# A change to a kernel

A Trainium2 kernel in raw Bass. Each change is traced through the code before it is run; then its result is given, and at the end why.

## The inputs

From the reference program:

~~~python
kernel_name = 'mk_dlrm_tower_d1_rec_r8_5889e6'
~~~

The reference program's inputs, by name, type and shape:

~~~text
dense_ctx: float32 [512, 16]
ids: int32 [512, 32]
tbl_0: float32 [1250, 64]
tbl_1: float32 [1250, 64]
tbl_2: float32 [12500, 64]
tbl_3: float32 [1250, 64]
tbl_4: float32 [12500, 64]
tbl_5: float32 [1250, 64]
tbl_6: float32 [12500, 64]
tbl_7: float32 [1250, 64]
tbl_8: float32 [1000, 64]
tbl_9: float32 [12500, 64]
tbl_10: float32 [125000, 64]
tbl_11: float32 [1250, 64]
tbl_12: float32 [1250, 64]
tbl_13: float32 [12500, 64]
tbl_14: float32 [12500, 64]
tbl_15: float32 [125000, 64]
tbl_16: float32 [1250, 64]
tbl_17: float32 [1000, 64]
tbl_18: float32 [1250, 64]
tbl_19: float32 [125000, 64]
tbl_20: float32 [1250, 64]
tbl_21: float32 [1000, 64]
tbl_22: float32 [1250, 64]
tbl_23: float32 [12500, 64]
tbl_24: float32 [1250, 64]
tbl_25: float32 [1250, 64]
tbl_26: float32 [1250, 64]
tbl_27: float32 [1250, 64]
tbl_28: float32 [1250, 64]
tbl_29: float32 [1250, 64]
tbl_30: float32 [1250, 64]
tbl_31: float32 [1250, 64]
W_top1: float32 [272, 512]
b_top1: float32 [512]
W_top2: float32 [512, 256]
b_top2: float32 [256]
W_top3: float32 [256, 1]
L0_rec_kernel: float32 [64, 496, 64]
L0_rec_W: float32 [256, 496]
L0_rec_b: float32 [256]
~~~

## The kernel

This version passes the check below.

~~~python
from contextlib import ExitStack
import concourse.bass as bass
from concourse import mybir
F32 = mybir.dt.float32
U32 = mybir.dt.uint32
I32 = mybir.dt.int32
ALU = mybir.AluOpType
ACT = mybir.ActivationFunctionType
P = 128
BATCH = 512
FIELDS = 32
EMB = 64
D1 = 256
CTX = 16
H1, H2 = 512, 256
BT = BATCH // P
CHUNKS = FIELDS // 2
SET = 4
FIRST_FIELDS = [8, 17]
FIELD = FIRST_FIELDS + [f for f in range(FIELDS) if f not in FIRST_FIELDS]
V_ROWS = 125
PER = 8
IOTA = 10
OH_RING = 8
GROUP = []
for c in range(CHUNKS):
    across = [(c, False, [[(i, 2 * c), (i, 2 * c + 1)] for i in (2 * a, 2 * a + 1)]) for a in range(c)]
    within = [(c, True, [[(2 * a + 1, 2 * a), (2 * a + 2, 2 * a + 3)] for a in (c - 3, c - 1)])] if c % SET == SET - 1 else []
    at = (len(GROUP) + 1) % 2
    GROUP += across[:at] + within + across[at:]
GROUPS = len(GROUP)
NT = 2 * GROUPS
FIRST_GROUP = [min(g for g in range(GROUPS) if GROUP[g][0] == c) if c else 0 for c in range(CHUNKS)]
BLOCK, BLOCK_OF = [], []
for g, (_, within, tiles) in enumerate(GROUP):
    BLOCK_OF.append(len(BLOCK))
    if within:
        BLOCK.append(((2 * g + 1, (1, ), tiles[1][1][0]), (2 * g, (0, ), tiles[0][0][0])))
        BLOCK.append(((2 * g, (1, ), tiles[0][1][0]), (2 * g + 1, (0, ), tiles[1][0][0])))
    else:
        BLOCK.append(((2 * g, (0, 1), tiles[0][0][0]), (2 * g + 1, (0, 1), tiles[1][0][0])))
BLOCKS = len(BLOCK)
KS = 8
SLICES = BLOCKS // KS
MATRICES = [BLOCK[s * KS + k][half] for s in range(SLICES) for half in range(2) for k in range(KS)]
NM = len(MATRICES)
FIRST_CHUNK = [min(GROUP[g][0] for g in range(GROUPS) if BLOCK_OF[g] >= s * KS) for s in range(SLICES)]
COLS = 4
SLOTS = 16
WINS = -(-NT // (COLS * SLOTS))
REDUCES = NT // COLS
CTX_ROWS = 96
K_EARLY = 4
T_RING = 3
PROD_RING = 4
G_RING = 8
LEAD = 3
def pair_index(i, j):
    return i * FIELDS - i * (i + 1) // 2 + (j - i - 1)
def plan():
    steps, chunks = [], 0
    for g in range(GROUPS):
        while chunks < CHUNKS and (chunks < 2 or g >= FIRST_GROUP[chunks] - min(LEAD, (chunks - 1) // 2)):
            steps.append(("fill", chunks))
            chunks += 1
        steps.append(("group", g))
    return steps
def build(nc, ids, ids_t, iota, pick, tables, kern, w_pairs, b_int, ctx_rows, w_ctx_rows, w1, b1, w2, b2, w3, ident, selector, out):
    steps = plan()
    with ExitStack() as ctx:
        def sb(name, shape, dt=F32):
            return ctx.enter_context(nc.sbuf_tensor(name, shape, dt))
        def sem(name):
            return ctx.enter_context(nc.semaphore(name))
        ids_sb = sb("ids_sb", [P, BT, FIELDS], U32)
        ids_bc = sb("ids_bc", [V_ROWS, 2, BATCH], I32)
        iota_sb = sb("iota_sb", list(iota.shape))
        table_sb = sb("table_sb", [V_ROWS, 2, PER, EMB])
        one_hot = sb("one_hot", [V_ROWS, OH_RING, BATCH])
        gathered = sb("gathered", [P, G_RING, BT, 2 * EMB])
        x_sb = sb("x_sb", [P, CHUNKS, BATCH])
        own_sb = sb("own_sb", [P, CHUNKS // 2, BATCH])
        k_sb = sb("k_sb", [P, BLOCKS, P])
        prod = sb("prod", [P, PROD_RING, 2, BATCH])
        pair_sums = sb("pair_sums", [P, WINS, BATCH])
        ident_sb = sb("ident_sb", [P, P])
        sel_sb = sb("sel_sb", [P, 2 * 32 - 2])
        w_pairs_sb = sb("w_pairs_sb", [P, WINS, D1])
        ctx_sb = sb("ctx_sb", [P, BATCH])
        w_ctx_sb = sb("w_ctx_sb", [P, H1])
        w1_sb = sb("w1_sb", [P, D1 // P, H1])
        w2_sb = sb("w2_sb", [P, H1 // P, H2])
        w3_sb = sb("w3_sb", [P, H2 // P])
        b_int_sb = sb("b_int_sb", [P, D1 // P])
        b1_sb = sb("b1_sb", [P, H1 // P])
        b2_sb = sb("b2_sb", [P, H2 // P])
        y_sb = sb("y_sb", [P, BT])
        z_sb = own_sb[:, 0:2]
        h1_sb = prod[:, 0:2].rearrange("p a b n -> p (a b) n")
        h2_sb = prod[:, 2]
        t_ps = ctx.enter_context(nc.psum_tensor("t_ps", [P, T_RING, 2, BATCH], F32))
        tp_ps = ctx.enter_context(nc.psum_tensor("tp_ps", [P, BATCH], F32))
        sum_ps = ctx.enter_context(nc.psum_tensor("sum_ps", [P, BATCH], F32))
        z_ps = [tp_ps[:], t_ps[:, (GROUPS - 3) % T_RING, 1, :]]
        y_ps = t_ps[:, (GROUPS - 3) % T_RING, 0, 0:BT]
        h1_ps = [t_ps[:, g % T_RING, h, :] for g in (GROUPS - 2, GROUPS - 1) for h in range(2)]
        h2_ps = [sum_ps[:], tp_ps[:]]
        ids_in = sem("ids_in")
        small_in = sem("small_in")
        ident_in = sem("ident_in")
        late_in = sem("late_in")
        k_in = [sem(f"k_in{s}") for s in range(SLICES)]
        rows_in = [sem(f"rows_in{r}") for r in range(G_RING)]
        one_hot_ready = sem("one_hot_ready")
        one_hot_used = sem("one_hot_used")
        filled = sem("filled")
        x_ready = sem("x_ready")
        t_ready = sem("t_ready")
        prod_ready = sem("prod_ready")
        prod_used = sem("prod_used")
        window_kept = sem("window_kept")
        z_done = sem("z_done")
        z_kept_a = sem("z_kept_a")
        z_kept_v = sem("z_kept_v")
        h1_done = sem("h1_done")
        h1_kept_a = sem("h1_kept_a")
        h1_kept_v = sem("h1_kept_v")
        h2_done = sem("h2_done")
        h2_kept_a = sem("h2_kept_a")
        h2_kept_v = sem("h2_kept_v")
        y_done = sem("y_done")
        y_kept = sem("y_kept")
        stored = sem("stored")
        block = ctx.enter_context(nc.Block())
        LATE = [(w_pairs_sb[:], w_pairs), (w1_sb[:], w1[0:D1].rearrange("(k p) n -> p k n", p=P)),
                (w2_sb[:], w2.rearrange("(k p) n -> p k n", p=P)), (ctx_sb[0:CTX_ROWS], ctx_rows),
                (ctx_sb[CTX_ROWS:CTX_ROWS + CTX], ctx_rows[0:CTX]), (w_ctx_sb[0:CTX_ROWS], w_ctx_rows),
                (w_ctx_sb[CTX_ROWS:CTX_ROWS + CTX], w_ctx_rows[0:CTX]),
                (w3_sb[:], w3), (b_int_sb[:], b_int), (b1_sb[:], b1), (b2_sb[:], b2)]
        n_late = 16 * len(LATE)
        @block.sync
        def _(sp):
            sp.dma_start(ids_sb[:], ids.bitcast(U32).rearrange("(t p) f -> p t f", p=P)).then_inc(ids_in, 16)
            sp.dma_start(ident_sb[:], ident).then_inc(ident_in, 16)
            sp.dma_start(sel_sb[:], selector).then_inc(ident_in, 16)
            for s in range(SLICES):
                if s == K_EARLY:
                    for dst, src in LATE:
                        sp.dma_start(dst, src).then_inc(late_in, 16)
                if s >= K_EARLY:
                    sp.wait_ge(filled, max(1, FIRST_CHUNK[s] - 3))
                for half in range(2):
                    n = (2 * s + half) * KS * P
                    sp.dma_start(k_sb[half * EMB:(half + 1) * EMB, KS * s:KS * (s + 1), :].rearrange("p g m -> p (g m)"),
                                 kern[:, n:n + KS * P]).then_inc(k_in[s], 16)
            sp.wait_ge(y_kept, 1)
            sp.dma_start(out.rearrange("(p t) a -> p (t a)", t=BT), y_sb[:]).then_inc(stored, 16)
            sp.wait_ge(stored, 16)
        @block.gpsimd
        def _(pool):
            pool.wait_ge(ids_in, 16)
            for n in range(CHUNKS - 1):
                if n >= G_RING:
                    pool.wait_ge(filled, n - G_RING + 2)
                for f in range(2):
                    field = FIELD[2 * (n + 1) + f]
                    for t in range(BT):
                        pool.indirect_dma_start(
                            gathered[:, n % G_RING, t, f * EMB:(f + 1) * EMB], None, tables[field],
                            bass.IndirectOffsetOnAxis(ap=ids_sb[:, t, field:field + 1], axis=0),
                        ).then_inc(rows_in[n % G_RING], 16)
        @block.tensor
        def _(pe):
            def pick_rows():
                for r in range(PER):
                    for f in range(2):
                        pe.wait_ge(one_hot_ready, 2 * r + f + 1)
                        mm = pe.matmul(tp_ps[f * EMB:(f + 1) * EMB, :], table_sb[:, f, r, :],
                                       one_hot[:, (2 * r + f) % OH_RING, :], start=(r == 0), stop=(r == PER - 1))
                        mm.then_inc(filled if 2 * r + f == 2 * PER - 1 else one_hot_used, 1)
            def turn(c):
                n = c - 1
                if n == 0:
                    pe.wait_ge(ident_in, 32)
                pe.wait_ge(x_ready, 2 * c)
                pe.wait_ge(rows_in[n % G_RING], 2 * BT * 16 * (n // G_RING + 1))
                for t in range(BT):
                    mm = pe.transpose(tp_ps[:, t * P:(t + 1) * P], gathered[:, n % G_RING, t], ident_sb[:])
                mm.then_inc(filled, 1)
            def products(g):
                c, within, tiles = GROUP[g]
                k = BLOCK_OF[g]
                for s in range(SLICES):
                    if k <= s * KS < k + 1 + within:
                        pe.wait_ge(k_in[s], 32)
                if g >= T_RING:
                    pe.wait_ge(prod_ready, g - T_RING + 1)
                if g == FIRST_GROUP[c]:
                    pe.wait_ge(x_ready, 2 * (c + 1))
                t = t_ps[:, g % T_RING]
                low, high = slice(0, EMB), slice(EMB, P)
                if not within:
                    a = tiles[0][0][0] // 2
                    pe.matmul(t[:, 0, :], k_sb[low, k, :], x_sb[low, a, :], start=True, stop=True)
                    pe.matmul(t[:, 1, :], k_sb[high, k, :], x_sb[high, a, :], start=True, stop=True).then_inc(t_ready, 1)
                    return
                a = c - SET + 1
                pe.matmul(t[low, 0, :], k_sb[high, k, low], x_sb[high, a, :], start=True, stop=True)
                pe.matmul(t[high, 1, :], k_sb[low, k, high], x_sb[low, a + 3, :], start=True, stop=True)
                reduce((g - 3) // 2)
                pe.matmul(t[low, 1, :], k_sb[high, k + 1, low], x_sb[high, a + 2, :], start=True, stop=True)
                pe.matmul(t[high, 0, :], k_sb[low, k + 1, high], x_sb[low, a + 1, :], start=True,
                          stop=True).then_inc(t_ready, 1)
            def reduce(q):
                if q < 0:
                    return
                w, k = q // SLOTS, q % SLOTS
                pe.wait_ge(prod_ready, 2 * q + 2)
                if k == 0 and w >= 1:
                    pe.wait_ge(window_kept, w)
                for j in range(COLS):
                    t = COLS * q + j
                    mm = pe.matmul(sum_ps[32 * j:32 * j + 32, :], sel_sb[:, 30 - 2 * k:62 - 2 * k],
                                   prod[:, (t // 2) % PROD_RING, t % 2, :], start=(k == 0),
                                   stop=(k == SLOTS - 1 or q == REDUCES - 1), tile_position=(0, 32 * j))
                mm.then_inc(prod_used, 1)
            def z_of(m, wins):
                for w in wins:
                    mm = pe.matmul(z_ps[m], w_pairs_sb[:, w, m * P:(m + 1) * P], pair_sums[:, w, :],
                                   start=(w == 0), stop=(w == WINS - 1))
                return mm
            for kind, n in steps:
                if kind == "fill":
                    if n:
                        turn(n)
                    else:
                        pick_rows()
                else:
                    products(n)
                    if n % 2 == 1 and not GROUP[n][1]:
                        reduce((n - 3) // 2)
            pe.wait_ge(late_in, n_late)
            pe.wait_ge(window_kept, WINS - 1)
            z_of(0, range(WINS - 1))
            pe.wait_ge(prod_ready, GROUPS - 2)
            z_of(1, range(WINS - 1))
            reduce(REDUCES - 1)
            for n in range(H1 // P):
                rows = slice(32 * n, 32 * n + CTX)
                pe.matmul(h1_ps[n], w_ctx_sb[rows, n * P:(n + 1) * P], ctx_sb[rows, :], start=True, stop=False)
            pe.wait_ge(window_kept, WINS)
            for m in range(2):
                z_of(m, [WINS - 1]).then_inc(z_done, 1)
            for m in range(2):
                pe.wait_ge((z_kept_a, z_kept_v)[m], 1)
                for n in range(H1 // P):
                    mm = pe.matmul(h1_ps[n], w1_sb[:, m, n * P:(n + 1) * P], z_sb[:, m, :], start=False, stop=(m == 1))
                    if m == 1:
                        mm.then_inc(h1_done, 1)
            for m in range(H1 // P):
                pe.wait_ge((h1_kept_a, h1_kept_v)[m % 2], m // 2 + 1)
                for n in range(H2 // P):
                    mm = pe.matmul(h2_ps[n], w2_sb[:, m, n * P:(n + 1) * P], h1_sb[:, m, :], start=(m == 0),
                                   stop=(m == H1 // P - 1))
                    if m == H1 // P - 1:
                        mm.then_inc(h2_done, 1)
            pe.wait_ge(h2_kept_a, 1)
            pe.wait_ge(h2_kept_v, 1)
            for t in range(BT):
                for m in range(H2 // P):
                    mm = pe.matmul(y_ps[:, t:t + 1], h2_sb[:, m, t::BT], w3_sb[:, m:m + 1], start=(m == 0),
                                   stop=(m == H2 // P - 1))
            mm.then_inc(y_done, 1)
        @block.scalar
        def _(act):
            for f in range(2):
                field = FIRST_FIELDS[f]
                act.dma_start(ids_bc[:, f, :], ids_t[field:field + 1, :].broadcast_to([V_ROWS, BATCH])).then_inc(small_in, 16)
                act.dma_start(table_sb[:, f].rearrange("p r e -> p (r e)"),
                              tables[field].rearrange("(p r) e -> p (r e)", r=PER)).then_inc(small_in, 16)
            act.dma_start(iota_sb[:], iota).then_inc(small_in, 16)
            def keep_window(w):
                act.wait_ge(prod_used, min(SLOTS * (w + 1), REDUCES))
                act.copy(pair_sums[:, w, :], sum_ps[:]).then_inc(window_kept, 1)
            for kind, n in steps:
                if kind == "fill":
                    act.wait_ge(filled, n + 1)
                    act.copy(x_sb[:, n, :], tp_ps[:]).then_inc(x_ready, 1)
                    rows = slice(n % 2 * EMB, (n % 2 + 1) * EMB)
                    act.copy(own_sb[rows, n // 2, :], tp_ps[rows, :]).then_inc(x_ready, 1)
                elif n % 2 == 1 and n >= 3 and (n - 3) // 2 % SLOTS == SLOTS - 1:
                    keep_window((n - 3) // 2 // SLOTS)
            keep_window(WINS - 1)
            act.wait_ge(late_in, n_late)
            act.wait_ge(z_done, 1)
            act.activation(z_sb[:, 0, :], z_ps[0], ACT.Identity, bias=b_int_sb[:, 0:1]).then_inc(z_kept_a, 1)
            for m in (0, 2):
                act.wait_ge(h1_done, m + 1)
                act.activation(h1_sb[:, m, :], h1_ps[m], ACT.Relu, bias=b1_sb[:, m:m + 1]).then_inc(h1_kept_a, 1)
            act.wait_ge(h2_done, 1)
            act.activation(h2_sb[:, 0, :], h2_ps[0], ACT.Relu, bias=b2_sb[:, 0:1]).then_inc(h2_kept_a, 1)
            act.wait_ge(y_done, 1)
            act.copy(y_sb[:], y_ps).then_inc(y_kept, 1)
        @block.vector
        def _(dve):
            dve.wait_ge(small_in, 80)
            for n in range(2 * PER):
                r, f = n // 2, n % 2
                if n >= OH_RING:
                    dve.wait_ge(one_hot_used, n - OH_RING + 1)
                dve.tensor_scalar(one_hot[:, n % OH_RING, :], ids_bc[:, f, :], iota_sb[:, IOTA + r:IOTA + r + 1], None,
                                  ALU.is_equal).then_inc(one_hot_ready, 1)
            for g in range(GROUPS):
                c, within, _ = GROUP[g]
                dve.wait_ge(t_ready, g + 1)
                if g >= PROD_RING:
                    dve.wait_ge(prod_used, (g - PROD_RING) // 2 + 1)
                if within:
                    s = c // SET * (SET // 2)
                    dve.wait_ge(x_ready, 2 * (c + 1))
                    q = own_sb[:, s:s + 2, :]
                else:
                    dve.wait_ge(x_ready, 2 * c + 1)
                    q = x_sb[:, c:c + 1, :].broadcast_to([P, 2, BATCH])
                dve.tensor_tensor(prod[:, g % PROD_RING], t_ps[:, g % T_RING], q, ALU.mult).then_inc(prod_ready, 1)
            dve.wait_ge(late_in, n_late)
            dve.wait_ge(z_done, 2)
            dve.tensor_scalar(z_sb[:, 1, :], z_ps[1], b_int_sb[:, 1:2], None, ALU.add).then_inc(z_kept_v, 1)
            for m in (1, 3):
                dve.wait_ge(h1_done, m + 1)
                dve.tensor_scalar(h1_sb[:, m, :], h1_ps[m], b1_sb[:, m:m + 1], 0.0, ALU.add, ALU.max).then_inc(h1_kept_v, 1)
            dve.wait_ge(h2_done, 2)
            dve.tensor_scalar(h2_sb[:, 1, :], h2_ps[1], b2_sb[:, 1:2], 0.0, ALU.add, ALU.max).then_inc(h2_kept_v, 1)
def kernel(**inputs):
    import numpy as np
    import concourse.bacc as bacc
    from concourse.bass_utils import run_bass_kernel_spmd
    kern = np.asarray(inputs["L0_rec_kernel"])
    w = np.asarray(inputs["L0_rec_W"])
    matrices = np.zeros((EMB, NM, 2, EMB), kern.dtype)
    for m, (t, halves, i) in enumerate(MATRICES):
        for h in halves:
            _, j = GROUP[t // 2][2][t % 2][h]
            a, b = FIELD[i], FIELD[j]
            pair = pair_index(min(a, b), max(a, b))
            matrices[:, m, h, :] = kern[:, pair, :].T if a < b else kern[:, pair, :]
    w_pairs = np.zeros((P, WINS, D1), w.dtype)
    for t in range(NT):
        for h in range(2):
            a, b = sorted(FIELD[i] for i in GROUP[t // 2][2][t % 2][h])
            q, k = t // COLS, t // COLS % SLOTS
            w_pairs[32 * (t % COLS) + 2 * k + h, q // SLOTS, :] = w[:, pair_index(a, b)]
    def three_times(rows):
        out = np.zeros((CTX_ROWS, rows.shape[1]), rows.dtype)
        for k in range(3):
            out[32 * k:32 * k + CTX] = rows
        return out
    selector = np.zeros((P, 62), np.float32)
    selector[0:EMB, 30] = 1
    selector[EMB:P, 31] = 1
    row_numbers = [np.arange(V_ROWS)[:, None] * per + np.arange(per) for per in (10, 8)]
    pick = np.zeros((P, 3 * EMB), np.float32)
    pick[np.arange(P), EMB + np.arange(P) % EMB] = 1
    arrays = {
        "ids_t": np.asarray(inputs["ids"]).T,
        "iota": np.concatenate(row_numbers, axis=1).astype(np.float32),
        "pick": pick,
        "ids": np.asarray(inputs["ids"]),
        **{f"tbl_{f}": np.asarray(inputs[f"tbl_{f}"]) for f in range(FIELDS)},
        "kern": matrices.reshape(EMB, NM * P),
        "w_pairs": w_pairs,
        "b_int": np.asarray(inputs["L0_rec_b"]).reshape(-1, P).T,
        "ctx_rows": three_times(np.asarray(inputs["dense_ctx"]).T),
        "w_ctx_rows": three_times(np.asarray(inputs["W_top1"])[D1:]),
        "w1": np.asarray(inputs["W_top1"]),
        "b1": np.asarray(inputs["b_top1"]).reshape(-1, P).T,
        "w2": np.asarray(inputs["W_top2"]),
        "b2": np.asarray(inputs["b_top2"]).reshape(-1, P).T,
        "w3": np.asarray(inputs["W_top3"]).reshape(-1, P).T,
        "ident": np.eye(P, dtype=np.float32),
        "selector": selector,
    }
    nc = bacc.Bacc("TRN2", target_bir_lowering=False, num_devices=1)
    arrays = {f"in_{name}": np.ascontiguousarray(a) for name, a in arrays.items()}
    aps = {name[3:]: nc.dram_tensor(name, a.shape, mybir.dt.from_np(a.dtype), kind="ExternalInput").ap()
           for name, a in arrays.items()}
    tables = [aps.pop(f"tbl_{f}") for f in range(FIELDS)]
    out = nc.dram_tensor("out_y", (BATCH, 1), F32, kind="ExternalOutput").ap()
    build(nc, tables=tables, out=out, **aps)
    return run_bass_kernel_spmd(nc, [arrays], core_ids=[0]).results[0]["out_y"]
~~~

## The check

Each version is built for the chip and then run in the instruction-level simulator with its race detector on. The run must end, and the outputs must be finite and agree with the reference within bounds. A version can fail by a data race, a semaphore race, a deadlock, NaN or inf, wrong values, a read of memory that it has not written, or a refusal by the build. The simulator fills memory that was never written with NaN and refuses most reads of bytes that still belong to an earlier tile. The race detector takes semaphore waits and drains, with what follows from them, as order. Queue order serves between TensorE's matmuls and transposes, except in the row-tile case below; on another engine it does not order a compute instruction's write after an earlier compute instruction's read, whatever the distance. It also counts as data races, when nothing orders them, two engines on one PSUM bank and 32-partition quadrant, reads included; two matmuls from different row tiles of one tiling mode into one bank and quadrant; and two Pool instructions in which different Q7 cores both read or both write the same 16 partitions, the cores being counted from each operand's start partition. A wait on an engine's compute instruction covers its earlier compute instructions. Most reads of SBUF or PSUM bytes last written under another tensor's name are refused, padding included.

## Change 1, to the kernel above

~~~diff
--- before.py
+++ after.py
@@ -55,6 +55,7 @@
 PROD_RING = 4
 G_RING = 8
 LEAD = 3
+HALF = BATCH // 2
 def pair_index(i, j):
     return i * FIELDS - i * (i + 1) // 2 + (j - i - 1)
 def plan():
@@ -91,10 +92,11 @@
         w1_sb = sb("w1_sb", [P, D1 // P, H1])
         w2_sb = sb("w2_sb", [P, H1 // P, H2])
         w3_sb = sb("w3_sb", [P, H2 // P])
+        w3_wide = sb("w3_wide", [P, H2 // P, 32])
         b_int_sb = sb("b_int_sb", [P, D1 // P])
         b1_sb = sb("b1_sb", [P, H1 // P])
         b2_sb = sb("b2_sb", [P, H2 // P])
-        y_sb = sb("y_sb", [P, BT])
+        y_sb = sb("y_sb", [P, P])
         z_sb = own_sb[:, 0:2]
         h1_sb = prod[:, 0:2].rearrange("p a b n -> p (a b) n")
         h2_sb = prod[:, 2]
@@ -102,13 +104,15 @@
         tp_ps = ctx.enter_context(nc.psum_tensor("tp_ps", [P, BATCH], F32))
         sum_ps = ctx.enter_context(nc.psum_tensor("sum_ps", [P, BATCH], F32))
         z_ps = [tp_ps[:], t_ps[:, (GROUPS - 3) % T_RING, 1, :]]
-        y_ps = t_ps[:, (GROUPS - 3) % T_RING, 0, 0:BT]
+        y_ps = t_ps[:, (GROUPS - 3) % T_RING, 0, 0:P]
         h1_ps = [t_ps[:, g % T_RING, h, :] for g in (GROUPS - 2, GROUPS - 1) for h in range(2)]
-        h2_ps = [sum_ps[:], tp_ps[:]]
+        h2_ps = [[bank[:, 0:HALF] for bank in banks] for banks in ((sum_ps, tp_ps), h1_ps[0:2])]
         ids_in = sem("ids_in")
         small_in = sem("small_in")
         ident_in = sem("ident_in")
         late_in = sem("late_in")
+        w3_cleared = sem("w3_cleared")
+        w3_ready = sem("w3_ready")
         k_in = [sem(f"k_in{s}") for s in range(SLICES)]
         rows_in = [sem(f"rows_in{r}") for r in range(G_RING)]
         one_hot_ready = sem("one_hot_ready")
@@ -154,10 +158,11 @@
                     sp.dma_start(k_sb[half * EMB:(half + 1) * EMB, KS * s:KS * (s + 1), :].rearrange("p g m -> p (g m)"),
                                  kern[:, n:n + KS * P]).then_inc(k_in[s], 16)
             sp.wait_ge(y_kept, 1)
-            sp.dma_start(out.rearrange("(p t) a -> p (t a)", t=BT), y_sb[:]).then_inc(stored, 16)
+            sp.dma_start(out.rearrange("(t n) a -> t (n a)", t=BT), y_sb[::32, :]).then_inc(stored, 16)
             sp.wait_ge(stored, 16)
         @block.gpsimd
         def _(pool):
+            pool.memset(w3_wide[:], 0.0).then_inc(w3_cleared, 1)
             pool.wait_ge(ids_in, 16)
             for n in range(CHUNKS - 1):
                 if n >= G_RING:
@@ -257,19 +262,24 @@
                     mm = pe.matmul(h1_ps[n], w1_sb[:, m, n * P:(n + 1) * P], z_sb[:, m, :], start=False, stop=(m == 1))
                     if m == 1:
                         mm.then_inc(h1_done, 1)
-            for m in range(H1 // P):
-                pe.wait_ge((h1_kept_a, h1_kept_v)[m % 2], m // 2 + 1)
-                for n in range(H2 // P):
-                    mm = pe.matmul(h2_ps[n], w2_sb[:, m, n * P:(n + 1) * P], h1_sb[:, m, :], start=(m == 0),
-                                   stop=(m == H1 // P - 1))
-                    if m == H1 // P - 1:
-                        mm.then_inc(h2_done, 1)
-            pe.wait_ge(h2_kept_a, 1)
-            pe.wait_ge(h2_kept_v, 1)
-            for t in range(BT):
+            for half in range(2):
+                part = slice(half * HALF, (half + 1) * HALF)
+                for m in range(H1 // P):
+                    if half == 0:
+                        pe.wait_ge((h1_kept_a, h1_kept_v)[m % 2], m // 2 + 1)
+                    for n in range(H2 // P):
+                        mm = pe.matmul(h2_ps[half][n], w2_sb[:, m, n * P:(n + 1) * P], h1_sb[:, m, part],
+                                       start=(m == 0), stop=(m == H1 // P - 1))
+                        if m == H1 // P - 1:
+                            mm.then_inc(h2_done, 1)
+            pe.wait_ge(w3_ready, 1)
+            for half in range(2):
+                pe.wait_ge(h2_kept_a, half + 1)
+                pe.wait_ge(h2_kept_v, half + 1)
                 for m in range(H2 // P):
-                    mm = pe.matmul(y_ps[:, t:t + 1], h2_sb[:, m, t::BT], w3_sb[:, m:m + 1], start=(m == 0),
-                                   stop=(m == H2 // P - 1))
+                    for t in (2 * half, 2 * half + 1):
+                        mm = pe.matmul(y_ps[32 * t:32 * t + 32, :], w3_wide[:, m, :], h2_sb[:, m, t * P:(t + 1) * P],
+                                       start=(m == 0), stop=(m == H2 // P - 1), tile_position=(0, 32 * t))
             mm.then_inc(y_done, 1)
         @block.scalar
         def _(act):
@@ -292,13 +302,17 @@
                     keep_window((n - 3) // 2 // SLOTS)
             keep_window(WINS - 1)
             act.wait_ge(late_in, n_late)
+            act.wait_ge(w3_cleared, 1)
+            act.copy(w3_wide[:, :, 0:1], w3_sb[:].rearrange("p (m a) -> p m a", a=1)).then_inc(w3_ready, 1)
             act.wait_ge(z_done, 1)
             act.activation(z_sb[:, 0, :], z_ps[0], ACT.Identity, bias=b_int_sb[:, 0:1]).then_inc(z_kept_a, 1)
             for m in (0, 2):
                 act.wait_ge(h1_done, m + 1)
                 act.activation(h1_sb[:, m, :], h1_ps[m], ACT.Relu, bias=b1_sb[:, m:m + 1]).then_inc(h1_kept_a, 1)
-            act.wait_ge(h2_done, 1)
-            act.activation(h2_sb[:, 0, :], h2_ps[0], ACT.Relu, bias=b2_sb[:, 0:1]).then_inc(h2_kept_a, 1)
+            for half in range(2):
+                part = slice(half * HALF, (half + 1) * HALF)
+                act.wait_ge(h2_done, 2 * half + 1)
+                act.activation(h2_sb[:, 0, part], h2_ps[half][0], ACT.Relu, bias=b2_sb[:, 0:1]).then_inc(h2_kept_a, 1)
             act.wait_ge(y_done, 1)
             act.copy(y_sb[:], y_ps).then_inc(y_kept, 1)
         @block.vector
@@ -329,8 +343,10 @@
             for m in (1, 3):
                 dve.wait_ge(h1_done, m + 1)
                 dve.tensor_scalar(h1_sb[:, m, :], h1_ps[m], b1_sb[:, m:m + 1], 0.0, ALU.add, ALU.max).then_inc(h1_kept_v, 1)
-            dve.wait_ge(h2_done, 2)
-            dve.tensor_scalar(h2_sb[:, 1, :], h2_ps[1], b2_sb[:, 1:2], 0.0, ALU.add, ALU.max).then_inc(h2_kept_v, 1)
+            for half in range(2):
+                part = slice(half * HALF, (half + 1) * HALF)
+                dve.wait_ge(h2_done, 2 * half + 2)
+                dve.tensor_scalar(h2_sb[:, 1, part], h2_ps[half][1], b2_sb[:, 1:2], 0.0, ALU.add, ALU.max).then_inc(h2_kept_v, 1)
 def kernel(**inputs):
     import numpy as np
     import concourse.bacc as bacc
~~~

### Trace

1. The hunks, in order.
 - `HALF = BATCH // 2` is 256.
 - New SBUF tensor `w3_wide` [128, 2, 32]; `y_sb` grows to [128, 128].
 - `y_ps` becomes 128 columns of its bank. `h2_ps` becomes two pairs of 256-column views: (`sum_ps`, `tp_ps`) and `h1_ps[0:2]`.
 - New semaphores `w3_cleared` and `w3_ready`.
 - The SP store reads `y_sb[::32, :]` into a reordered view of `out`.
 - Pool clears `w3_wide` first.
 - PE runs layer 2 in two batch halves, then layer 3 with `w3_wide` stationary in four column tiles.
 - ACT copies `w3_sb` into column 0 of `w3_wide`. ACT and DVE evacuate `h2` in halves.

2. Constants. Across groups number 0+1+...+15 = 120 and within groups 4, so GROUPS = 124, NT = 248, BLOCKS = 128 and WINS = 4. The last ring slots are 121 % 3 = 1, 122 % 3 = 2 and 123 % 3 = 0. So `y_ps` is slot 1 half 0, `z_ps[1]` is slot 1 half 1, `h1_ps[0:2]` is slot 2, and `h1_ps[2:4]` is slot 0. Each (slot, half) holds 512 fp32 words, one 2 KiB bank.

3. Space. Growth is 256 + 496 = 752 bytes per partition. The large tensors are k_sb 65536, x_sb 32768, and one_hot, gathered, own_sb and prod at 16384 each. With the rest the old total is 198008 bytes and the new one 198760, against about 208 KiB (212992). It fits with more than 13 KiB left, and PSUM allocation is unchanged.

4. Is `w3_wide` written in order before its read? Pool runs `pool.memset(w3_wide[:], 0.0).then_inc(w3_cleared, 1)` as its first instruction, waiting on nothing. ACT runs `act.wait_ge(late_in, n_late)`, which covers the `w3_sb` load, then `act.wait_ge(w3_cleared, 1)`, then the copy. Both sides of the copy are [128, 2, 1]: `w3_wide[:, :, 0:1]` and the rearranged `w3_sb`. PE runs `pe.wait_ge(w3_ready, 1)` before the first use. Each pair of writer and reader has a wait, and the memset's output starts at partition 0, as do the SBUF operands of Pool's indirect DMAs, so no two Q7 cores meet.

5. Could the new ACT waits stall a cycle? They come after `keep_window(WINS - 1)` and before `z_done`. Neither `late_in` nor `w3_cleared` depends on anything later in ACT: the late DMAs are issued by SP before its `filled` waits for slices 4 onward. PE reaches `z_done` without needing `w3_ready`. No cycle forms.

6. Layer 2, half 0. PE writes `sum_ps[:, 0:256]` and `tp_ps[:, 0:256]` from `h1_sb[:, m, 0:256]`. Who last read those banks? ACT read `sum_ps` in the last window copy, and `pe.wait_ge(window_kept, WINS)` precedes. ACT read `tp_ps` as `z_ps[0]`, and PE has waited on `z_kept_a`. For m = 0..3 the waits are a>=1, v>=1, a>=2, v>=2, as before. Both banks are free when written.

7. Layer 2, half 1, is riskier: PE overwrites `h1_ps[0]` and `h1_ps[1]`, with no waits because of `if half == 0`. ACT reads `h1_ps[0]` with its first `h1_kept_a`, DVE reads `h1_ps[1]` with its first `h1_kept_v`. Half 0 already waited for both to reach 2, earlier in PE's own queue. The banks' readers have finished, and `h1_sb` is complete. `start=(m == 0)` clears the old bits in each bank over all four quadrants, so no old `h1` sum is added.

8. Do evacuation and matmul meet in a bank? `h2_done` goes 1 (`sum_ps` finished), 2 (`tp_ps`), 3 (`h1_ps[0]`), 4 (`h1_ps[1]`). ACT waits for 1 and 3, DVE for 2 and 4. With ACT on `sum_ps` at value 1, the remaining PE work of half 0 is in `tp_ps`; half 1 is in slot 2. At value 3 ACT reads `h1_ps[0]` while PE finishes `h1_ps[1]`. Layer 3 then writes slot 1 half 0. No bank is shared between engines, and all increments come from one in-order engine: TensorE matmuls complete in program order by the Trainium skill's TensorE page.

9. `h2_sb` is `prod[:, 2]`. The reduces that read it precede `h2_done` on PE, so the writes by ACT and DVE are ordered. ACT writes row m = 0 and DVE row m = 1, each in halves. PE half 0 waits for 1 and 1 and reads t = 0, 1, columns 0..255. Half 1 waits for 2 and 2 and reads 256..511. While PE reads the first half, the engines may write only the second; the byte ranges are disjoint.

10. Layer 3. K = 128, M = 32, N = 128; output `y_ps[32t:32t+32, :]` with `tile_position=(0, 32 * t)`, the same form that `reduce` uses. For half 0 the order is (m0,t0), (m0,t1), (m1,t0), (m1,t1): two accumulation groups are open at once in one bank. Does t1's `start` clear t0's sum? The Trainium skill's PSUM page gives the zero region as bank × written quadrant, and t0 and t1 are quadrants 0 and 1. The sums survive; all four tiles also use row tile 0, so no row tiles collide.

11. The bank of `y_ps`: DVE last read it for group 121, and `pe.wait_ge(prod_ready, GROUPS - 2)` demands 122 products, groups 0..121. `z_ps[1]` lies in the other half of that slot, another bank.

12. Output. All 128 partitions × 128 columns of `y_ps` are written; rows other than 32t hold zeros from the cleared weights, so ACT's full copy reads nothing unwritten. `y_done` sits on the last matmul (t = 3, m = 1).

13. The store: `y_sb[::32, :]` has shape [4, 128], partitions 0, 32, 64, 96; `out` as "t (n a)" is [4, 128] with element t*128+n. Row 32t column n holds batch column t*128+n, as the moving slice `t * P:(t + 1) * P` gives. The old interleaving `t::BT` and its matching store disappeared together. Is a 32-row partition step legal? The Trainium skill's SBUF page limits the one-row step to compute engines; for DMA its DMA page asks that partitions come from dim 0, which holds here. SP waits on `y_kept`, and the semaphore still receives 16.

14. Weighing. No unordered access, cycle, unwritten read or wrong index was found. The riskiest new access is half 1 of layer 2 over `h1_ps[0:2]`, closed by half 0's `pe.wait_ge((h1_kept_a, h1_kept_v)[m % 2], m // 2 + 1)`. What is left is a small doubt about the stepped partition slice in the store. The forecast is a pass.

Verdict before the run: it passes the check (chance of passing: 91 in 100).

### Result

The version passed the check. It also gave the right result on a Trainium2 chip.

## Why change 1 passed

A near version failed with a data race:

~~~text
PsumBankConflict: PSUM bank conflict (core 0): Activation READ(sum_ps) and the earlier PE WRITE(sum_ps) both use PSUM bank 7, partitions 0-31, and nothing orders them: the earlier instruction is PE instruction #615 and engine Activation is only synchronized with PE instructions through #607.
Prior Instruction I-1374 :  PE Matmult out=[dt.float32@sum_ps_set+256:[[512, 128], [1, 256]]] in=[dt.float32@prod_set+1792:[[4096, 128], [1, 256]], dt.float32@w2_sb_set+768:[[1024, 128], [1, 128]]] start_tensor_calc=False stop_tensor_calc=True tile_size=(128, 128) tile_position=(0, 0)  update:S[h2_done]++1
[cut]
~~~

From that version to this one:

~~~diff
--- before.py
+++ after.py
@@ -107,5 +107,5 @@
         y_ps = t_ps[:, (GROUPS - 3) % T_RING, 0, 0:P]
         h1_ps = [t_ps[:, g % T_RING, h, :] for g in (GROUPS - 2, GROUPS - 1) for h in range(2)]
-        h2_ps = [sum_ps[:], tp_ps[:]]
+        h2_ps = [[bank[:, 0:HALF] for bank in banks] for banks in ((sum_ps, tp_ps), h1_ps[0:2])]
         ids_in = sem("ids_in")
         small_in = sem("small_in")
@@ -269,5 +269,5 @@
                         pe.wait_ge((h1_kept_a, h1_kept_v)[m % 2], m // 2 + 1)
                     for n in range(H2 // P):
-                        mm = pe.matmul(h2_ps[n][:, part], w2_sb[:, m, n * P:(n + 1) * P], h1_sb[:, m, part],
+                        mm = pe.matmul(h2_ps[half][n], w2_sb[:, m, n * P:(n + 1) * P], h1_sb[:, m, part],
                                        start=(m == 0), stop=(m == H1 // P - 1))
                         if m == H1 // P - 1:
@@ -313,5 +313,5 @@
                 part = slice(half * HALF, (half + 1) * HALF)
                 act.wait_ge(h2_done, 2 * half + 1)
-                act.activation(h2_sb[:, 0, part], h2_ps[0][:, part], ACT.Relu, bias=b2_sb[:, 0:1]).then_inc(h2_kept_a, 1)
+                act.activation(h2_sb[:, 0, part], h2_ps[half][0], ACT.Relu, bias=b2_sb[:, 0:1]).then_inc(h2_kept_a, 1)
             act.wait_ge(y_done, 1)
             act.copy(y_sb[:], y_ps).then_inc(y_kept, 1)
@@ -347,5 +347,5 @@
                 part = slice(half * HALF, (half + 1) * HALF)
                 dve.wait_ge(h2_done, 2 * half + 2)
-                dve.tensor_scalar(h2_sb[:, 1, part], h2_ps[1][:, part], b2_sb[:, 1:2], 0.0, ALU.add, ALU.max).then_inc(h2_kept_v, 1)
+                dve.tensor_scalar(h2_sb[:, 1, part], h2_ps[half][1], b2_sb[:, 1:2], 0.0, ALU.add, ALU.max).then_inc(h2_kept_v, 1)
 def kernel(**inputs):
     import numpy as np
~~~

The place most likely to break is the overlap in layer 2. As soon as `h2_done` reaches 1, ACT may read half 0's result, while PE goes straight on to half 1 with no wait. What keeps this right is `h2_ps = [[bank[:, 0:HALF] for bank in banks] for banks in ((sum_ps, tp_ps), h1_ps[0:2])]`, which gives half 1 banks of its own.

The near version kept `[sum_ps[:], tp_ps[:]]` and separated the halves by columns. Its message shows PE #615 writing `sum_ps_set+256`, which is half 1, m = 3, n = 0, while ACT was synchronized only through #607, half 0's last `sum_ps` matmul. So ACT's read was the half 0 evacuation. Disjoint columns do not help. The deciding rule is that two engines conflict on one bank and quadrant when nothing orders them, as the message says, and whatever the columns, as the Trainium skill's PSUM page says. DVE on `tp_ps` likely had the same fault; the message does not name that pair.

Reusing `h1_ps[0:2]` is safe because half 0 has already executed `pe.wait_ge((h1_kept_a, h1_kept_v)[m % 2], m // 2 + 1)`, so both readers of those banks are done. `start=(m == 0)` restarts the sums.

The trace in hindsight. The forecast was right. Step 8 decided it, by following `h2_done` from 1 to 4 against the bank of each matmul, and step 7 closed the reuse of `h1_ps[0:2]`. The recounts agree: 124 groups, last ring slots 1, 2 and 0, and 198760 bytes. The pass settles for the simulator, and the chip run for the chip's result, the doubt left over the stepped store `y_sb[::32, :]`. No step rested on left-out lines.

To carry over. When a layer is split into parts so that one part is evacuated while the next is computed, check that the parts lie in different PSUM banks or different 32-partition quadrants, not merely different columns, and that the earlier readers of any reused bank and quadrant have been waited for.
